# A change to a kernel

A Trainium2 kernel in raw Bass. Each change is traced through the code before it is run; then its result is given, and at the end why.

## The inputs

From the reference program:

~~~python
kernel_name = 'mk_seq_preln_d1_jaxref_r8_92be91'
_drawn_inputs = setup_inputs
def setup_inputs(seed: int=0):
    np.random.seed(seed)
    _w = jnp.asarray
    def _L0_attn_setup():
        import jax, jax.numpy as jnp
        import numpy as np
        B, L, D = (2, 256, 256)
        H, HK = (32, 8)
        HD = D // H
        W = 128
        key = jax.random.key(seed)
        ks = jax.random.split(key, 5)
        s = 1.0 / np.sqrt(D).astype(np.float32)
        return {'x': jax.random.normal(ks[0], (B, L, D), jnp.float32), 'wq': jax.random.normal(ks[1], (D, D), jnp.float32) * s, 'wk': jax.random.normal(ks[2], (D, HK * HD), jnp.float32) * s, 'wv': jax.random.normal(ks[3], (D, HK * HD), jnp.float32) * s, 'wo': jax.random.normal(ks[4], (D, D), jnp.float32) * s}
    _L0_attn_in = _L0_attn_setup()
    def _L0_ffn_setup():
        import jax, jax.numpy as jnp
        import numpy as np
        E, TOPK, H, I, NSH = (8, 2, 256, 640, 2)
        B, S = (2, 128)
        key = jax.random.key(seed)
        ks = jax.random.split(key, 8)
        sc = 0.02
        return {'x': jax.random.normal(ks[0], (B, S, H), dtype=jnp.float32), 'w_router': jax.random.normal(ks[1], (E, H), dtype=jnp.float32), 'wg': jax.random.normal(ks[2], (E, I, H), dtype=jnp.float32) * sc, 'wu': jax.random.normal(ks[3], (E, I, H), dtype=jnp.float32) * sc, 'wd': jax.random.normal(ks[4], (E, H, I), dtype=jnp.float32) * sc, 'sg': jax.random.normal(ks[5], (NSH, I, H), dtype=jnp.float32) * sc, 'su': jax.random.normal(ks[6], (NSH, I, H), dtype=jnp.float32) * sc, 'sd': jax.random.normal(ks[7], (NSH, H, I), dtype=jnp.float32) * sc}
    _L0_ffn_in = _L0_ffn_setup()
    _d = {'L0_attn_x': _L0_attn_in['x'], 'L0_attn_wq': _L0_attn_in['wq'], 'L0_attn_wk': _L0_attn_in['wk'], 'L0_attn_wv': _L0_attn_in['wv'], 'L0_attn_wo': _L0_attn_in['wo'], 'L0_ffn_w_router': _L0_ffn_in['w_router'], 'L0_ffn_wg': _L0_ffn_in['wg'], 'L0_ffn_wu': _L0_ffn_in['wu'], 'L0_ffn_wd': _L0_ffn_in['wd'], 'L0_ffn_sg': _L0_ffn_in['sg'], 'L0_ffn_su': _L0_ffn_in['su'], 'L0_ffn_sd': _L0_ffn_in['sd']}
    _x0 = _d['L0_attn_x']
    _d['L0_attn_x'] = jax.random.normal(jax.random.fold_in(jax.random.key(seed), 1), (2, 1024, 256), dtype=_x0.dtype)
    del _x0
    return _d
def setup_inputs(seed=0):
    import zlib
    import numpy as np
    out = dict(_drawn_inputs(seed))
    spreads = {}
    factors = {'L0_ffn_w_router': 3.41, 'L0_ffn_wg': 2.991, 'L0_ffn_wu': 2.963, 'L0_ffn_wd': 2.961}
    for name, (base, spread) in spreads.items():
        noise = np.random.default_rng([zlib.crc32(name.encode()), seed]).standard_normal(out[name].shape)
        drawn = base * np.exp(spread * noise) if base else spread * noise
        out[name] = jnp.asarray(drawn.astype(out[name].dtype))
    for name, factor in factors.items():
        out[name] = (out[name] * factor).astype(out[name].dtype)
    return out
~~~

## The kernel

This version passes the check below. Parts that the changes do not touch are left out, as marked.

~~~python
from contextlib import ExitStack
import numpy as np
import concourse.bass as bass
from concourse import mybir
P = 128
B, L, D = 2, 1024, 256
T = B * L
NT = T // P
H, KV, HD = 32, 8, 8
REP = H // KV
BAND = 128
E, TOPK, I, NSH = 8, 2, 640, 2
KD = D // P
KI = I // P
NC = 4
CT = T // NC
TPC = CT // P
NG = B * KV
# ... lines 19 to 24 left out
PARTS = 3
ROWS = PARTS * PARTS * HD
SHIFT_ROWS = 2
PARTNERS = (3, 2, 2)
PAIR_ROWS = HD * sum(PARTNERS)
HALF = P // 2
# ... lines 31 to 46 left out
QC, KT = L // 512, L // P
# ... lines 48 to 54 left out
def tiles_of(a):
    masked = [2 * a, 2 * a - 1 if a else 2, 2 * a + 1]
    return masked + [kt for kt in range(KT) if kt not in masked]
UNIT = [(a, kt) for a in range(QP) for kt in tiles_of(a)]
UNITS = len(UNIT)
def source_of(a):
    return a * KT
def below_of(a):
    return a * KT + 1
def own_of(a):
    return a * KT + 2
# ... lines 66 to 72 left out
def buffers():
    buf, turn = [], [0, 1, 2]
    for k in range(UNITS):
        if k % KT == 3 and k // KT in (1, 3):
# ... lines 77 to 89 left out
def value_order():
    order, at = [], [[] for _ in range(UNITS)]
    for a in range(QP):
        x = a * KT
        for j, units in ((x + 3, (x + 1, x + 3)), (x + 6, (x,)), (x + 7, (x + 2, x + 4)), (x + 9, (x + 5, x + 6)), (x + 11, (x + 7,))):
            order += units
            back, j = divmod(j, UNITS)
# ... lines 97 to 104 left out
VALUE_NO, VALUES_AT = value_order()
# ... lines 106 to 112 left out
def build(nc, x, wq, wk, wv, wo, wr, wexp, wsh, out):
    q_scr = nc.dram_tensor("q_scr", [PARTS, NG, HD, REP * L], BF16).ap()
    k_scr = nc.dram_tensor("k_scr", [PARTS, NG * HD, L], BF16).ap()
    shift_scr = nc.dram_tensor("shift_scr", [NG, SHIFT_ROWS, REP * KT, P], BF16).ap()
    w_scr = nc.dram_tensor("w_scr", [E * BLOCKS, P, 2, BW], F32).ap()
    o_scr = nc.dram_tensor("o_scr", [QC, NG, REP, 2 * HD, CT], F32).ap()
    xn_scr = nc.dram_tensor("xn_scr", [T + P, D], F32).ap()
    ctx = ExitStack()
    with ctx:
        def sb(name, shape, dt=F32):
            return ctx.enter_context(nc.sbuf_tensor(name, shape, dt))[tuple(slice(None) for _ in shape)]
        def sem(name):
            return ctx.enter_context(nc.semaphore(name))
        xres = sb("xres", [P, NT, D])
        ident = sb("ident", [P, P])
        stats = sb("stats", [P, TPC, 6])
        meanvar = sb("meanvar", [P, TPC, 2])
        rstd = sb("rstd", [P, TPC])
        wo_sb = sb("wo_sb", [P, KD, D])
        wr_sb = sb("wr_sb", [P, KD, E])
        logits = sb("logits", [P, NT, E])
        rt = sb("rt", [P, 10, NT, E])
        per_t = sb("per_t", [P, 8, NT])
        per_e = sb("per_e", [P, 6, E])
        token_less_T = sb("token_less_T", [P, NT])
        slot_w = sb("slot_w", [P, NTILE])
        slot_from = sb("slot_from", [P, NTILE], I32)
        slot_to = sb("slot_to", [P, NTILE], I32)
        slot_f = sb("slot_f", [P, NTILE])
        row_no = sb("row_no", [P, NTILE])
        column = sb("column", [P, P])
        now_from = sb("now_from", [P, 2], I32)
        now_to = sb("now_to", [P, 2], I32)
        tile_ef = sb("tile_ef", [P, NTILE])
        tile_slot = sb("tile_slot", [P, NTILE], I32)
        tile_need = sb("tile_need", [P, NTILE], I32)
        tile_after = sb("tile_after", [P, NTILE], I32)
        tile_first = sb("tile_first", [P, NTILE])
        adds_before = sb("adds_before", [P, NTILE])
        last_pairs = sb("last_pairs", [P, 1], I32)
        tile_end = sb("tile_end", [P, E], I32)
        steps = sb("steps", [P, NTILE])
        tile_starts = sb("tile_starts", [P, NTILE + 1])
        prio = sb("prio", [P, NT, E])
# ... lines 157 to 162 stand in the diff
        WSLOT = 2 * WEXP
        ARENA = 29952
        fence = sb("fence", [P, 2 * WSLOT + ARENA])
        start = nc.sbuf_base - 4 * (2 * WSLOT + ARENA)
        def at(name, shape, dt, word):
            return nc.alloc_sbuf_tensor_at(name, shape, dt, offset=start + 4 * word)[tuple(slice(None) for _ in shape)]
        wr_all = at("wr_all", [P, WSLOTS, BLOCKS, 2, BW], F32R, 0)
# ... lines 170 to 173 left out
        hsh = at("hsh", [P, HR, 2, CT], F32R, 2 * WSLOT + HSH)
        w_staged = wr_all[:, 1, 1:3]
        parts = at("parts", [P, 2, 3, PARTS, CT], BF16, 0)
# ... lines 177 to 182 left out
        prob = carve(RING * REP * QW).rearrange("p (c h q) -> p c h q", c=RING, h=REP)
        ring_end = top[0]
        top[0] = 0
        xn1 = carve(2 * TPC * D).rearrange("p (s t d) -> p s t d", s=2, d=D)
        x1T = carve(2 * KD * CT).rearrange("p (s k t) -> p s k t", s=2, k=KD)
        rem = carve(2 * 3 * CT).rearrange("p (s m t) -> p s m t", s=2, m=3)
        assert top[0] <= ring_end
        top[0] = 0
        gqst = carve(REP * L // 2).bitcast(BF16).rearrange("p (h q) -> p h q", h=REP)
        gkst = carve(L // 2).bitcast(BF16)
        top[0] = WSLOT
        xnc = carve(TPC * D).rearrange("p (t d) -> p t d", d=D)
        xTc = carve(KD * CT).rearrange("p (k t) -> p k t", k=KD)
# ... lines 196 to 202 left out
        pos_hot = [xres[:, TPC:3 * TPC, :].rearrange("p t d -> p (t d)").rearrange("p (t q) -> p t q", t=NT),
                   carve(NT * P).rearrange("p (t q) -> p t q", t=NT)]
        top[0] = HSH + HR * 2 * CT
        gsh = carve(2 * CT).rearrange("p (s t) -> p s t", s=2)
        hsf = carve(2 * CT).rearrange("p (s t) -> p s t", s=2)
        top[0] = ring_end
        wq_sb = carve(KD * D).rearrange("p (k n) -> p k n", k=KD)
        wk_sb = carve(KD * KV * HD).rearrange("p (k n) -> p k n", k=KD)
        wv_sb = carve(KD * KV * HD).rearrange("p (k n) -> p k n", k=KD)
        after_w = top[0]
        bandmask = carve((2 * KT - 1) * P)
        maxjunk = carve(2 * L).rearrange("p (s k) -> p s k", s=2)
        after_masks = top[0]
        top[0] = ring_end
        numer = carve(KD * CT).rearrange("p (k t) -> p k t", k=KD)
        denom = carve(KD * CT).rearrange("p (k t) -> p k t", k=KD)
# ... lines 219 to 223 left out
        vaug = carve(NG * KT * 32).rearrange("p (g t c) -> p g t c", g=NG, t=KT)
        vst = carve(2 * KT * 32).rearrange("p (s t c) -> p s t c", s=2, t=KT)
        qst = carve(2 * REP // 2 * L // 2).bitcast(BF16).rearrange("p (s h q) -> p s h q", s=2, h=REP // 2)
        kst = carve(2 * L // 2).bitcast(BF16).rearrange("p (s k) -> p s k", s=2)
        rowmax = carve(REP * KT)
        headsum = carve(2 * 32 // 2).bitcast(BF16).rearrange("p (w c) -> p w c", w=2)
        squares = carve(2 * 3 * CT // 2).bitcast(BF16).rearrange("p (s m t) -> p s m t", s=2, m=3)
        norms = carve(NC)
# ... lines 232 to 235 left out
        ones_row = carve(P)
        shift = carve(SHIFT_ROWS * P // 2).bitcast(BF16).rearrange("p (a q) -> p a q", a=SHIFT_ROWS)
        zero = carve(D)
        assert top[0] <= ARENA - QC * 512
        top[0] = ARENA - QC * 512
        osb = carve(QC * 512).rearrange("p (s q) -> p s q", s=QC)
        xsb = xres[:, 0:2, :]
# ... lines 243 to 249 left out
        ps = ctx.enter_context(nc.psum_tensor("ps", [P, 8, 512], F32))[:, :, :]
        w_in, const = sem("w_in"), sem("const")
        dve_step, pool_step = sem("dve_step"), sem("pool_step")
        a_xn, a_tp, a_xT, a_proj, a_v, a_vsb = (sem(n) for n in ("a_xn", "a_tp", "a_xT", "a_proj", "a_v", "a_vsb"))
        a_p0, a_rem, a_p1, a_p2 = (sem(n) for n in ("a_p0", "a_rem", "a_p1", "a_p2"))
        qk_stored = [sem("qk_stored0"), sem("qk_stored1")]
        shift_stored = sem("shift_stored")
        m_in, m_scores, m_free, m_t, m_shift = (sem(n) for n in ("m_in", "m_scores", "m_free", "m_t", "m_shift"))
        m_step = sem("m_step")
        st_in = [sem("st_in0"), sem("st_in1")]
        s_ready, s_free, masked, p_free, acc_free = (sem(n) for n in ("s_ready", "s_free", "masked", "p_free", "acc_free"))
        v_staged, merged, keep_ready = sem("v_staged"), sem("merged"), sem("keep_ready")
        o_stored = [sem("o_stored0"), sem("o_stored1")]
        c_in, c_oT, c_proj, c_xn, c_kept, c_tp = (sem(n) for n in ("c_in", "c_oT", "c_proj", "c_xn", "c_kept", "c_tp"))
        c_xT, c_xTc, c_lg, c_lsb = (sem(n) for n in ("c_xT", "c_xTc", "c_lg", "c_lsb"))
        r_exp, r_sel, r_rank, r_hot, r_table, r_tiles, r_index = (sem(n) for n in (
            "r_exp", "r_sel", "r_rank", "r_hot", "r_table", "r_tiles", "r_index"))
        w_raw, w_stored = [sem("w_raw0"), sem("w_raw1")], [sem("w_stored0"), sem("w_stored1")]
        w_hi, w_split, w_ready = sem("w_hi"), sem("w_split"), sem("w_ready")
        w_loaded = [sem(f"w_loaded{n}") for n in range(WSLOTS)]
        c_xlo, s_hi, s_split, e_xlo, e_hThi, r_pos, r_pos_hot, r_place = (sem(n) for n in (
            "c_xlo", "s_hi", "s_split", "e_xlo", "e_hThi", "r_pos", "r_pos_hot", "r_place"))
        s_gu, s_act, s_hid, s_down, s_out = (sem(n) for n in ("s_gu", "s_act", "s_hid", "s_down", "s_out"))
        e_in = [sem("e_in0"), sem("e_in1")]
        e_tx, e_xT, e_gu, e_act, e_hid, e_th, e_hT, e_mm, e_y = (sem(n) for n in (
            "e_tx", "e_xT", "e_gu", "e_act", "e_hid", "e_th", "e_hT", "e_mm", "e_y"))
# ... lines 276 to 281 stand in the diff
        x_in = [sem(f"x_in{c}") for c in range(NC)]
        a_sq, a_norm, u_norm, u_top, u_root, u_row, u_bias, u_flag = (sem(n) for n in (
            "a_sq", "a_norm", "u_norm", "u_top", "u_root", "u_row", "u_bias", "u_flag"))
        u_shift, u_step, a_normax = sem("u_shift"), sem("u_step"), sem("a_normax")
        band_ready = sem("band_ready")
        N_FIRST = 4
        N_CONST = 13
        A_LN = 2 * TPC + 1 + TPC - 1
        A_DVE = A_LN
        C_DVE = 4 + TPC + 2 * TPC + 1 + TPC - 1
# ... lines 292 to 295 left out
        def wait_apart(eng, what, value):
            eng.wait_ge(what, value)
            eng.sem_inc(apart, 1)
        def layernorm(eng, src, dst, base, n0, xn_done, round_):
            n = n0
            for t in range(TPC):
                nc.vector.bn_stats(stats[:, t, :], src(t)).then_inc(dve_step, 1)
                n += 1
            for t in range(TPC):
                wait_apart(eng, dve_step, base + n0 + t + 1)
                nc.vector.bn_aggr(meanvar[:, t, :], stats[:, t, :]).then_inc(dve_step, 1)
                n += 1
            eng.wait_ge(dve_step, base + n)
            nc.vector.tensor_scalar(rstd[:, :], meanvar[:, :, 1], EPS, None, ALU.add).then_inc(ln_var, 1)
            eng.wait_ge(ln_sd, round_)
            nc.vector.reciprocal(rstd[:, :], rstd[:, :]).then_inc(dve_step, 1)
            n += 1
            eng.wait_ge(dve_step, base + n)
            for t in range(TPC):
                last = nc.vector.tensor_scalar(dst(t), src(t), meanvar[:, t, 0:1], rstd[:, t:t + 1],
                                               ALU.subtract, ALU.mult)
                if t < TPC - 1:
# ... lines 318 to 321 left out
        LEAST_PAIRS = TOPK * T // P // 2
        def for_pairs(eng, ahead, body):
            pairs = eng.value_load(last_pairs[0:1, 0:1], min_val=LEAST_PAIRS - 2, max_val=NTILE // 2 - 2)
            with eng.Fori(0, LEAST_PAIRS - ahead) as i:
                body(i)
            with eng.Fori(LEAST_PAIRS - ahead, NTILE // 2 - ahead) as i:
# ... lines 328 to 348 stand in the diff
                                 q_scr[:, ds(n, 1)].rearrange("a o d x -> (o d) a x")).then_inc(m_in, 16)
                    sp.dma_start(gkst[r * 24:(r + 1) * 24, :],
                                 k_scr[r, ds(n * HD, HD), :].unsqueeze(1).to_broadcast([HD, PARTS, L])) \
# ... lines 352 to 358 stand in the diff
                            .then_inc(st_in[s], 16)
                        sp.dma_start(kst[r0:r0 + m * HD, s, :],
# ... lines 361 to 373 stand in the diff
                    sp.wait_ge(const, N_CONST)
                    for n in range(2):
                        load_stack(n, n)
# ... lines 377 to 383 stand in the diff
            sp.wait_ge(u_flag, 1)
            with sp.If(sp.value_load(flag[0:1, 0:1], min_val=0, max_val=1) > 0):
                for qc in range(QC):
                    sp.wait_ge(qk_stored[qc], B * QK_STORE + FIRST)
                with sp.Fori(0, NG) as n:
                    sp.wait_ge(m_scores, n * (REP * KT) + FIRST)
                    load_all_products(n)
                    sp.wait_ge(m_shift, n + 1 + FIRST)
                    sp.dma_start(shift_scr[ds(n, 1)].rearrange("o a r q -> r (o a) q"), shift[0:REP * KT, :, :]) \
# ... lines 393 to 407 stand in the diff
            def store_acc(n, qc):
                sp.wait_ge(acc_free, n * QC + (2 + qc + 1))
                for h in range(REP):
                    sp.dma_start(o_scr[qc, ds(n, 1), h, :, :].rearrange("o r t -> (o r) t"),
                                 osb[32 * h:32 * h + 2 * HD, qc, :]).then_inc(o_stored[qc], 16)
            def load_raw(n, blocks, first):
# ... lines 414 to 440 left out
            for qc in range(QC):
                sp.wait_ge(qk_stored[qc], B * QK_STORE + FIRST)
# ... lines 443 to 448 left out
            def load_sums(c):
                b, qc = divmod(c, QC)
                for k in range(KD):
                    for part, dst in ((0, numer), (1, denom)):
                        n0 = b * KV + k * (KV // 2)
                        sp.dma_start(dst[:, k, :], o_scr[qc, n0:n0 + KV // 2, :, part * HD:(part + 1) * HD, :]
                                     .rearrange("n h d t -> (n h) d t")).then_inc(c_in, 16)
            sp.wait_ge(o_stored[0], 16 * REP * KV + FIRST)
            load_sums(0)
            group_io(NG - 1, 1, False, False, False)
            for c in range(1, NC):
                b, qc = divmod(c, QC)
                sp.wait_ge(o_stored[qc], 16 * REP * KV * (b + 1) + FIRST)
# ... lines 462 to 464 left out
            for qc in range(QC):
                sp.wait_ge(o_stored[qc], 16 * REP * NG + FIRST)
            for p in range(2):
                sp.wait_ge(w_stored[p], 16 * SPLIT_PAIRS + FIRST)
            def load_expert(e):
# ... lines 470 to 474 left out
                sp.sem_inc(w_ready, 1)
            load_expert(0)
            def store_rows(c):
                sp.wait_ge(s_out, c * TPC + TPC + FIRST)
                sp.dma_start(out[c * CT:(c + 1) * CT, :].rearrange("(t p) d -> p t d", p=P),
                             xres[:, c * TPC:(c + 1) * TPC, :]).then_inc(row_out[c], 16)
            for c in range(NC - 1):
                store_rows(c)
            sp.wait_ge(c_lsb, NC + FIRST)
            sp.wait_ge(c_kept, 16 * NC + FIRST)
# ... lines 485 to 489 left out
            store_rows(NC - 1)
# ... lines 491 to 500 left out
        def _(pool):
            n = [0]
            def step(ins):
                n[0] += 1
                ins.then_inc(pool_step, 1)
                pool.wait_ge(pool_step, n[0])
            step(nc.gpsimd.memset(ident[:, :], 0.0))
            nc.gpsimd.affine_select(out=ident[:, :], in_=ident[:, :], compare_op=ALU.not_equal, fill=1.0, base=0,
                                    pattern=[[-1, P]], channel_multiplier=1).then_inc(ident_ready, 1)
            nc.gpsimd.memset(zero[:, :], 0.0).then_inc(zero_ready, 1)
            pool.wait_ge(zero_ready, 1)
            for p, rows in enumerate((xn_scr, out)):
                pool.dma_start(rows[T:T + P, :], zero).then_inc(e_added[p], 16)
            step(nc.gpsimd.memset(headsum[:, :, :], 1.0))
            for w, rows in enumerate((REP * HD, HD)):
                step(nc.gpsimd.affine_select(out=headsum[:, w, :], in_=headsum[:, w, :], compare_op=ALU.is_ge, fill=0.0,
                                             base=0, pattern=[[-rows, 32]], channel_multiplier=1))
# ... lines 518 to 527 stand in the diff
                                    pattern=[[1, P]], channel_multiplier=-1).then_inc(const, 1)
            nc.gpsimd.memset(onesb[:, :], 1.0).then_inc(const, 1)
            nc.gpsimd.iota(steps[:, :], [[1, NTILE]], base=0, channel_multiplier=0,
                           allow_small_or_imprecise_dtypes=True).then_inc(const, 1)
            nc.gpsimd.memset(tile_first[:, :], 1.0).then_inc(const, 1)
            nc.gpsimd.iota(adds_before[:, :].rearrange("p (i a) -> p i a", a=2), [[16, NTILE // 2], [16, 2]], base=0,
                           channel_multiplier=0, allow_small_or_imprecise_dtypes=True).then_inc(const, 1)
            nc.gpsimd.iota(row_no[:, :], [[0, NTILE]], base=0, channel_multiplier=1,
                           allow_small_or_imprecise_dtypes=True).then_inc(const, 1)
            nc.gpsimd.iota(column[:, :], [[1, P]], base=0, channel_multiplier=0,
                           allow_small_or_imprecise_dtypes=True).then_inc(const, 1)
            nc.gpsimd.iota(token_less_T[:, :], [[P, NT]], base=-T, channel_multiplier=1,
                           allow_small_or_imprecise_dtypes=True).then_inc(const, 1)
            nc.gpsimd.iota(tile_starts[:, :], [[P, NTILE + 1]], base=0, channel_multiplier=0,
                           allow_small_or_imprecise_dtypes=True).then_inc(const, 1)
            for p in range(2):
# ... lines 544 to 549 stand in the diff
                                         base=(KT - 1) * P, pattern=[[-1, wide]], channel_multiplier=1))
            nc.gpsimd.affine_select(out=bandmask[:, :], in_=bandmask[:, :], compare_op=ALU.is_ge, fill=0.0,
                                    base=BAND - (KT - 1) * P, pattern=[[1, wide]], channel_multiplier=-1) \
                .then_inc(band_ready, 1)
            for keep, own in ((keep_own, True), (keep_below, False)):
                step(nc.gpsimd.memset(keep[:, :], 1.0))
                nc.gpsimd.affine_select(out=keep[:, :], in_=keep[:, :], compare_op=ALU.is_ge if own else ALU.is_gt, fill=0.0,
                                        base=0, pattern=[[-1 if own else 1, P]], channel_multiplier=1 if own else -1) \
                    .then_inc(keep_ready, 1)
            def keep_part(dst, src, own):
                nc.gpsimd.affine_select(
                    out=dst, in_=src, compare_op=ALU.is_ge if own else ALU.is_gt, fill=0.0, base=0,
                    pattern=[[0, REP], [-1 if own else 1, P]], channel_multiplier=1 if own else -1).then_inc(masked, 1)
# ... lines 563 to 595 left out
            def add(j, i, p, n):
# ... lines 597 to 605 left out
                pool.sem_inc(y_free, 1)
            pool.wait_ge(c_kept, 16 * NC + FIRST)
# ... lines 608 to 615 left out
            for c in range(NC):
# ... lines 617 to 627 left out
        def _(act):
            act.sem_inc(s_free, BUFS)
# ... lines 630 to 632 left out
            def xT1_out(c):
                act.wait_ge(a_tp, c + 1)
                for k in range(KD):
                    nc.scalar.copy(x1T[:, c % 2, k, :], ps[:, k, :]).then_inc(a_xT, 1)
            def first_parts(c):
                qc = c % QC
                act.wait_ge(qk_stored[qc], c // QC * QK_STORE + FIRST)
                for m in range(3):
                    r = P if m < 2 else KV * HD
                    act.wait_ge(a_proj, c * 3 + m + 1)
                    nc.scalar.copy(parts[0:r, qc, m, 0, :], ps[0:r, 2 + m, :]).then_inc(a_p0, 1)
                    act.wait_ge(a_p0, c * 3 + m + 1)
# ... lines 645 to 650 stand in the diff
            xT1_out(0)
            root(2)
            for c in range(NC):
                first_parts(c)
                if c + 1 < NC:
# ... lines 656 to 663 stand in the diff
                    back, v = tenant_before(k, SLOT)
                    act.wait_ge(p_free, n * UNITS + (UNITS * (1 - back) + VALUE_NO[v] + 1))
                    act.wait_ge(s_ready, n * UNITS + (k + 1))
                    if k in MERGE_NO:
                        act.wait_ge(merged, n * NMERGE + (MERGE_NO[k] + 1))
                    score = ps[:, 2 * BUF[k]:2 * BUF[k] + 2, :]
                    if k == source_of(0):
                        nc.scalar.activation(prob[:, SLOT[k], :, 0:P],
                                             score.rearrange("p b (h q) -> p (b h) q", q=QW)[:, :, 0:P], ACT.Exp,
                                             scale=SCALE).then_inc(s_free, 1)
                    else:
                        nc.scalar.activation(prob[:, SLOT[k], :, :].rearrange("p h q -> p (h q)"),
                                             score.rearrange("p b x -> p (b x)"), ACT.Exp, scale=SCALE).then_inc(s_free, 1)
            def x2_out(c):
                act.wait_ge(c_tp, c + 1)
                for k in range(KD):
                    nc.scalar.copy(x2T[:, 0, k, ds(c * CT, CT)], ps[:, 6 + k, :]).then_inc(c_xT, 1)
                act.dma_start(xn_scr[ds(c * CT, CT), :].rearrange("(t p) d -> p t d", p=P), xnc).then_inc(c_kept, 16)
            STEPS = NSH * KI
            def shared(c, more):
                for q in range(STEPS):
# ... lines 685 to 688 left out
                    nc.scalar.copy(hsh[:, q % HR, 0, :], hsf[:, q % 2, :]).then_inc(s_hi, 1)
                    if more and q == 4:
                        root(c + (NC + 2))
                    if more and q == 7:
                        x2_out(c + 1)
            root(NC + 1)
            x2_out(0)
            with act.Fori(0, NC - 1) as c:
                shared(c, True)
            act.wait_ge(c_lsb, NC + FIRST)
            nc.scalar.activation(rt[:, 0, :, :], logits[:, :, :], ACT.Exp, scale=-1.0).then_inc(r_exp, 1)
            shared(NC - 1, False)
            def xT_out(j, p):
                act.wait_ge(e_tx, j + 1)
                nc.scalar.copy(xsT[:, p, 0], ps[:, 7, 0:D].rearrange("p (k t) -> p k t", k=KD)).then_inc(e_xT, 1)
            def hT_out(j, p):
                act.wait_ge(e_th, j + 1)
                nc.scalar.copy(hidT[:, p, 0].rearrange("p k t -> p (k t)"),
# ... lines 707 to 723 left out
            gate(j + 1, 1)
            hT_out(j + 1, 1)
        @block.vector
        def _(dve):
            dve.sem_inc(m_free, 2)
            dve.sem_inc(a_p1, 3)
# ... lines 730 to 737 stand in the diff
                for m in range(3):
                    r = P if m < 2 else KV * HD
                    dve.wait_ge(a_p0, c * 3 + m + 1)
                    nc.vector.tensor_tensor(rem[0:r, qc, m, :], ps[0:r, 2 + m, :], parts[0:r, qc, m, 0, :],
                                            ALU.subtract).then_inc(a_rem, 1)
                    dve.wait_ge(a_p1, c * 3 + (m + 1 + 3))
                    nc.vector.tensor_tensor(parts[0:r, qc, m, 2, :], rem[0:r, qc, m, :], parts[0:r, qc, m, 1, :],
                                            ALU.subtract).then_inc(a_p2, 1)
                dve.wait_ge(a_v, c + 1)
                nc.vector.tensor_copy(vaug[:, b * KV:(b + 1) * KV, qc * TPC:(qc + 1) * TPC, 0:HD],
                                      ps[:, 5, 0:TPC * KV * HD].rearrange("p (t g d) -> p g t d", t=TPC, g=KV)) \
# ... lines 749 to 753 left out
            dve.wait_ge(first_const, N_FIRST)
            for c in range(NC):
                last_parts(c)
                if c + 2 < NC:
                    norm1(c + 2)
            dve.wait_ge(a_p2, NC * 3)
            dve.wait_ge(a_normax, NC + FIRST)
            dve.wait_ge(const, N_CONST)
# ... lines 762 to 769 left out
            nc.vector.tensor_scalar(norm_row[0:1, 2:3], norm_row[0:1, 2:3], SCALE * SCALE * ROUNDING, 1e30,
                                    ALU.mult, ALU.min).then_inc(u_top, 1)
            dve.wait_ge(u_root, 1)
            nc.vector.tensor_scalar(norm_row[0:1, 4:5], norm_row[0:1, 3:4], BOUNDED, None, ALU.is_le).then_inc(u_step, 1)
            dve.wait_ge(u_step, 3)
            nc.vector.tensor_scalar(flag[0:1, :], norm_row[0:1, 4:5], -1.0, 1.0, ALU.mult, ALU.add).then_inc(u_flag, 1)
# ... lines 776 to 781 stand in the diff
            with dve.If(dve.value_load(flag[0:1, 0:1], min_val=0, max_val=1) > 0):
                dve.wait_ge(band_ready, 1)
                with dve.Fori(0, NG) as g:
                    for q in range(REP * KT):
                        wait_apart(dve, m_scores, g * (REP * KT) + (q + 1) + FIRST)
                        w0 = (KT - 1 - q % KT) * P
                        nc.vector.tensor_tensor_reduce(
                            out=maxjunk[:, q % 2, :], in0=ps[:, 2 * (q % 2):2 * (q % 2) + 2, :].rearrange("p b n -> p (b n)"),
                            in1=bandmask[:, w0:w0 + L], scale=1.0, scalar=-3.0e38, op0=ALU.add, op1=ALU.max,
# ... lines 791 to 793 left out
                    nc.vector.tensor_scalar(shift[0:REP * KT, 0, :], ps[0:REP * KT, 7, 0:P], -1.0, None, ALU.mult) \
                        .then_inc(m_step, 1)
                    dve.wait_ge(m_step, g + 1)
                    nc.vector.scalar_tensor_tensor(out=shift[0:REP * KT, 1, :], in0=ps[0:REP * KT, 7, 0:P], scalar=-1.0,
                                                   in1=shift[0:REP * KT, 0, :], op0=ALU.mult, op1=ALU.subtract) \
                        .then_inc(m_shift, 1)
            def stage_values(g, s):
                nc.vector.tensor_copy(vst[:, s, :, :], vaug[:, ds(g, 1), :, :].rearrange("p o t c -> p (o t) c")) \
                    .then_inc(v_staged, 1)
            def acc_out(g, qc):
                dve.wait_ge(p_free, g * UNITS + (UNITS + (qc + 1) * (UNITS // QC)))
                dve.wait_ge(o_stored[qc], g * (16 * REP) + FIRST)
                nc.vector.tensor_copy(osb[:, qc, :], ps[:, 6 + qc, :]).then_inc(acc_free, 1)
# ... lines 807 to 809 left out
            def merge_left(g, a):
                wait_apart(dve, s_ready, g * UNITS + (below_of(a) + 1))
                nc.vector.copy_predicated(half_of(below_of(a), False),
                                          keep_own[:, :].bitcast(I32).unsqueeze(1).to_broadcast([P, REP, P]),
                                          half_of(source_of(a), False)).then_inc(merged, 1)
            def merge_right(g, a):
# ... lines 816 to 818 left out
                nc.vector.copy_predicated(half_of(own_of(a), True),
                                          keep_below[:, :].bitcast(I32).unsqueeze(1).to_broadcast([P, REP, P]),
# ... lines 821 to 832 left out
            def shared_place(n, p):
                j, block = divmod(n * 2 + p - E * BLOCKS, BLOCKS)
# ... lines 835 to 855 left out
            def x_rows(c, t):
                return xres[:, ds(c * TPC + t, 1), :].rearrange("p o d -> p (o d)")
            first_base = base
            INVERT = 4
            def invert(c, i):
                if i == 0:
                    dve.wait_ge(c_in, c * 64 + 64)
                n = CT // INVERT
# ... lines 864 to 867 left out
            def new_rows(c):
                n = INVERT
                for t in range(TPC):
# ... lines 871 to 876 left out
                n = layernorm(dve, lambda t: x_rows(c, t), lambda t: xnc[:, t, :], c * C_DVE + first_base, n, c_xn,
                              c + (NC + 1))
                assert n == C_DVE, (n, C_DVE)
            def xT_copy(c):
# ... lines 881 to 884 left out
                nc.vector.tensor_tensor(x2T[:, 1, :, ds(c * CT, CT)], xTc, x2T[:, 0, :, ds(c * CT, CT)].bitcast(F32),
# ... lines 886 to 1005 left out
            def tiles():
                link(nc.vector.tensor_tensor(cmp, ends.unsqueeze(1).to_broadcast([P, NTILE, E]),
                                             steps[:, :].unsqueeze(2).to_broadcast([P, NTILE, E]), ALU.is_le))
# ... lines 1009 to 1025 left out
            def slot_rows(k):
                slot, w, tile_no, hot = (slot0, slot1)[k], (w1, w2)[k], wsum, tile_hot[k]
                over_tiles = lambda v, n: v.unsqueeze(2).to_broadcast([P, NT, n])
                link(nc.vector.tensor_tensor(from_tile, over_tiles(slot, NTILE + 1),
                                             tile_starts[:, :].unsqueeze(1).to_broadcast([P, NT, NTILE + 1]), ALU.is_ge))
# ... lines 1031 to 1036 left out
            def place_rows(k):
# ... lines 1038 to 1040 left out
                else:
                    dve.wait_ge(c_kept, 16 * NC + FIRST)
                dve.wait_ge(r_pos, k + 1)
                nc.vector.tensor_tensor(pos_hot[k], column[:, :].unsqueeze(1).to_broadcast([P, NT, P]),
                                        (slot0, slot1)[k].unsqueeze(2).to_broadcast([P, NT, P]), ALU.is_equal) \
# ... lines 1046 to 1058 left out
            shared(NC - 1, False, (select_second, weigh, count_rows, count_tiles_and_place,
# ... lines 1060 to 1095 left out
            y_out(j + 1, 1)
        @block.tensor
        def _(pe):
            def transpose_x(c):
                pe.wait_ge(a_xn, c + 1)
                for k in range(KD):
                    for t in range(TPC):
# ... lines 1103 to 1109 stand in the diff
            for c in range(NC):
                pe.wait_ge(a_xT, c * KD + KD)
                for m in range(3):
                    w = wq_sb[:, :, m * P:(m + 1) * P] if m < 2 else wk_sb
                    r = P if m < 2 else KV * HD
                    pe.wait_ge(a_p1, c * 3 + (m + 1))
                    for k in range(KD):
# ... lines 1117 to 1130 stand in the diff
                    last = nc.tensor.matmul(ps[32 * m:32 * m + 32, 6, :], headsum[:, m // 2, :],
                                            squares[:, c % QC, m, :], start=True, stop=True)
                last.then_inc(a_norm, 1)
            pe.wait_ge(u_norm, 1)
            nc.tensor.transpose(ps[0:1, 7, 0:96], norm[0:96, :], ident[0:96, 0:96]).then_inc(u_row, 1)
            pe.wait_ge(u_flag, 2)
# ... lines 1137 to 1145 stand in the diff
                        for qt in range(KT):
                            q = h * KT + qt
                            pe.wait_ge(m_free, n * (REP * KT) + (q + 1))
                            for half in range(2):
                                last = nc.tensor.matmul(ps[:, 2 * (q % 2) + half, :], gqst[0:ROWS, h, qt * P:(qt + 1) * P],
                                                        gkst[0:ROWS, half * 512:(half + 1) * 512], start=True, stop=True)
                            last.then_inc(m_scores, 1)
                    pe.wait_ge(m_free, n * (REP * KT) + (REP * KT + 2))
                    pe.wait_ge(m_shift, n + FIRST)
                    nc.tensor.transpose(ps[0:REP * KT, 7, 0:P], rowmax[:, :], ident[:, :]).then_inc(m_t, 1)
                pe.wait_ge(m_shift, NG + FIRST)
            def scores(n, s, turn, k):
                if k == 0:
                    pe.wait_ge(st_in[s], turn * PAIR_IN + PAIR_IN)
# ... lines 1160 to 1166 left out
                for half in range(2):
                    r0 = half * HALF
                    last = nc.tensor.matmul(ps[:, 2 * BUF[k] + half, :], kst[r0:r0 + HALF, s, kt * P:(kt + 1) * P],
                                            qst[r0:r0 + HALF, s, :, a * QW:(a + 1) * QW], start=True, stop=True)
                last.then_inc(s_ready, 1)
            def values(n, s, k):
                a, kt = UNIT[k]
                qc, no = a // 2, VALUE_NO[k]
# ... lines 1175 to 1180 left out
                if no % (UNITS // QC) == 0:
                    pe.wait_ge(acc_free, n * QC + (qc + 1))
                for h in range(REP):
                    last = nc.tensor.matmul(ps[32 * h:32 * h + 32, 6 + qc, a % 2 * QW:(a % 2 + 1) * QW], vst[:, s, kt, :],
                                            prob[:, SLOT[k], h, :], start=(no % KT == 0), stop=(no % KT == KT - 1))
# ... lines 1186 to 1197 left out
            SPILL = 1 + max(j for j in range(UNITS) if any(back for back, _ in VALUES_AT[j]))
            def group(n, s, turn):
                for j in range(SPILL, UNITS):
                    turn_of(n, s, turn, j, True, True)
                for j in range(SPILL):
                    turn_of(n + 1, 1 - s, turn + s, j, True, True)
            for k in range(LAG):
# ... lines 1205 to 1210 stand in the diff
            group(NG - 2, 0, NG // 2 - 1)
            for j in range(SPILL, UNITS):
                turn_of(NG - 1, 1, NG // 2 - 1, j, True, False)
            for j in range(SPILL):
                for back, k in VALUES_AT[j]:
                    if back:
                        values(NG - 1, 1, k)
            pe.wait_ge(acc_free, 2 + NG * QC)
            def project(c):
                pe.wait_ge(c_oT, c + 1)
                pe.wait_ge(c_lsb, c + FIRST)
                for t in range(TPC):
# ... lines 1223 to 1228 left out
            def transpose_rows(c):
                pe.wait_ge(c_xn, c + 1)
                for k in range(KD):
                    for t in range(TPC):
                        last = nc.tensor.transpose(ps[:, 6 + k, t * P:(t + 1) * P], xnc[:, t, k * P:(k + 1) * P],
                                                   ident[:, :])
                last.then_inc(c_tp, 1)
            def router(c):
                pe.wait_ge(c_xTc, c + 1)
                for t in range(TPC):
# ... lines 1239 to 1258 left out
            def shared_up(c, q):
                pe.wait_ge(s_hid, c * STEPS + max(q - 1, 0) + FIRST)
                for half in range(2):
                    o = half * I + (q % KI) * P
                    for k in range(KD):
                        for w, v in PRODUCTS:
                            last = nc.tensor.matmul(ps[:, 2 * (q % 2) + half, :], wr_all[:, q // KI, k, w, o:o + P],
                                                    x2T[:, v, k, ds(c * CT, CT)], start=(k == 0 and w + v == 0),
                                                    stop=(k == KD - 1 and (w, v) == PRODUCTS[-1]))
                last.then_inc(s_gu, 1)
            def shared_down(c, q):
                if q == 0:
                    pe.wait_ge(s_out, c * TPC + FIRST)
                pe.wait_ge(s_split, c * STEPS + (q + 1))
                o = (q % KI) * D
                for t in range(TPC):
# ... lines 1275 to 1303 left out
            with pe.Fori(0, NC - 1) as c:
                shared(c, True)
            shared(NC - 1, False)
            pe.wait_ge(r_tiles, 5)
            def routed_xT(j, p, half):
                pe.wait_ge(e_in[p], half * 16 + 16)
                pe.wait_ge(e_xlo, j + FIRST)
                for k in range(KD):
                    last = nc.tensor.transpose(ps[:, 7, k * P:(k + 1) * P], xsb[:, p, k * P:(k + 1) * P], ident[:, :])
                last.then_inc(e_tx, 1)
            PIECES = [(n0, min(512, 2 * I - n0)) for n0 in range(0, 2 * I, 512)]
# ... lines 1315 to 1362 left out
            def pair_of_tiles(i):
# ... lines 1364 to 1368 left out
                _, slot_3 = routed_rest(j + 1, 1, lambda: slot_2, i + 1, lambda: slot_tile(j + 3))
                routed_down(j + 1, 1, slot_1)
                routed_up_first(j + 3, 1, slot_3)
            pe.wait_ge(s_out, NC * TPC + FIRST)
# ... lines 1373 to 1404 left out
~~~

## The check

Each version is built for the chip and then run in the instruction-level simulator with its race detector on. The run must end, and the outputs must be finite and agree with the reference within bounds. A version can fail by a data race, a semaphore race, a deadlock, NaN or inf, wrong values, a read of memory that it has not written, or a refusal by the build. The simulator fills memory that was never written with NaN and refuses most reads of bytes that still belong to an earlier tile.

## Change 1, to the kernel above

~~~diff
--- before.py
+++ after.py
@@ -157,6 +157,7 @@
         selb = sb("selb", [P, NT, E], BF16)
         before = sb("before", [P, P], BF16)
         onesb = sb("onesb", [P, P], BF16)
+        exp_of_one = sb("exp_of_one", [P, 1])
         keep_own = sb("keep_own", [P, P])
         keep_below = sb("keep_below", [P, P])
         WEXP = BLOCKS * BW
@@ -276,6 +277,7 @@
         row_out = [sem(f"row_out{c}") for c in range(NC)]
         e_added = [sem("e_added0"), sem("e_added1")]
         y_free, now_ix = sem("y_free"), sem("now_ix")
+        shift_low, shift_high = sem("shift_low"), sem("shift_high")
         apart = sem("apart")
         ln_var, ln_sd = sem("ln_var"), sem("ln_sd")
         first_const, zero_ready, ident_ready = sem("first_const"), sem("zero_ready"), sem("ident_ready")
@@ -328,21 +330,31 @@
                 with eng.If(pairs > i + (ahead - 2)):
                     body(i)
             return pairs
+        q_rows = q_scr.rearrange("a n d (h l) -> a (n d h) l", l=L)
+        def store_parts(eng, c):
+            b, qc = divmod(c, QC)
+            for m in range(3):
+                eng.wait_ge(a_p2, c * 3 + m + 1)
+                r0, r = (b * (H * HD) + m * P, P) if m < 2 else (b * (KV * HD), KV * HD)
+                rows = (q_rows if m < 2 else k_scr)[:, r0:r0 + r, qc * CT:(qc + 1) * CT]
+                eng.dma_start(rows.rearrange("a r t -> r a t"), parts[0:r, qc, m, :, :]).then_inc(qk_stored[qc], 16)
         @block.sync
         def _(sp):
+            def load_rows(eng, t0, t1, c):
+                eng.dma_start(xres[:, t0:t1, :], x[t0 * P:t1 * P, :].rearrange("(t p) d -> p t d", p=P)) \
+                    .then_inc(x_in[c], 16)
+            load_rows(sp, 0, TPC // 2, 0)
             for one in (*qk_stored, m_scores, shift_stored, *o_stored, c_proj, c_kept, m_shift, s_hid, s_out, e_xT,
                         e_hid, e_hT, e_y, e_xlo, e_mm, *w_stored, a_vsb, a_normax, c_lsb):
                 sp.sem_inc(one, FIRST)
             sp.sem_inc(w_split, 2)
-            for c in range(NC):
-                sp.dma_start(xres[:, c * TPC:(c + 1) * TPC, :],
-                             x[c * CT:(c + 1) * CT, :].rearrange("(t p) d -> p t d", p=P)).then_inc(x_in[c], 16)
+            for c in range(1, NC):
+                load_rows(sp, c * TPC, (c + 1) * TPC, c)
             sp.wait_ge(zero_ready, 1)
             for n in range(2):
                 sp.dma_start(shift_scr[n * 8:(n + 1) * 8].rearrange("n a r q -> (n a r) q")
                              .rearrange("(p x) q -> p (x q)", p=P),
                              zero.bitcast(BF16)[:, 0:512]).then_inc(shift_stored, 16)
-            q_rows = q_scr.rearrange("a n d (h l) -> a (n d h) l", l=L)
             def load_all_products(n):
                 for r in range(PARTS):
                     sp.dma_start(gqst[r * 24:(r + 1) * 24, :, :],
@@ -352,7 +364,7 @@
                         .then_inc(m_in, 16)
             def load_stack(n, s):
                 for half in range(2):
-                    x0, r0 = half * (REP // 2 * L), half * HALF
+                    x0, r0 = half * (REP // 2 * L), half * HALF + SHIFT_ROWS
                     for r, m in enumerate(PARTNERS):
                         sp.dma_start(qst[r0:r0 + m * HD, s, :, :],
                                      q_scr[0:m, ds(n, 1), :, x0:x0 + REP // 2 * L].rearrange("a o d x -> (o d) a x")) \
@@ -361,13 +373,8 @@
                                      k_scr[r, ds(n * HD, HD), :].unsqueeze(1).to_broadcast([HD, m, L])) \
                             .then_inc(st_in[s], 16)
                         r0 += m * HD
-            for c in range(NC):
-                b, qc = divmod(c, QC)
-                for m in range(3):
-                    sp.wait_ge(a_p2, c * 3 + m + 1)
-                    r0, r = (b * (H * HD) + m * P, P) if m < 2 else (b * (KV * HD), KV * HD)
-                    rows = (q_rows if m < 2 else k_scr)[:, r0:r0 + r, qc * CT:(qc + 1) * CT]
-                    sp.dma_start(rows.rearrange("a r t -> r a t"), parts[0:r, qc, m, :, :]).then_inc(qk_stored[qc], 16)
+            for c in range(NC - 1):
+                store_parts(sp, c)
                 if c == QC - 1:
                     for n in range(QC):
                         sp.wait_ge(qk_stored[n], QK_STORE + FIRST)
@@ -377,7 +384,7 @@
             sp.wait_ge(shift_stored, 32 + FIRST)
             def load_shift(n, s):
                 for half in range(2):
-                    r0, n0 = half * HALF + PAIR_ROWS, half * (REP // 2 * KT)
+                    r0, n0 = half * HALF, half * (REP // 2 * KT)
                     sp.dma_start(qst[r0:r0 + SHIFT_ROWS, s, :, :],
                                  shift_scr[ds(n, 1), :, n0:n0 + REP // 2 * KT, :]
                                  .rearrange("o a (h t) q -> (o a) h (t q)", h=REP // 2)).then_inc(st_in[s], 16)
@@ -393,15 +400,19 @@
                         .then_inc(shift_stored, 16)
                 sp.wait_ge(shift_stored, 32 + 16 * NG + FIRST)
                 sp.wait_ge(m_scores, NG * REP * KT + FIRST)
+                sp.wait_ge(shift_low, 2)
+                sp.wait_ge(shift_high, 2)
                 load_shift(0, 0)
                 load_shift(1, 1)
             with sp.Else():
+                for s in range(2):
+                    sp.wait_ge(shift_low, s + 1)
+                    sp.wait_ge(shift_high, s + 1)
+                    sp.sem_inc(st_in[s], 32)
                 sp.wait_ge(u_bias, 1)
                 sp.dma_start(shift_scr[:, 0].rearrange("n r q -> n (r q)").rearrange("n (y x) -> n y x", x=512),
                              shift_fill).then_inc(shift_stored, 16)
                 sp.wait_ge(shift_stored, 48 + FIRST)
-                load_shift(0, 0)
-                load_shift(1, 1)
             def load_pair(n, s):
                 load_stack(n, s)
                 load_shift(n, s)
@@ -518,10 +529,6 @@
                 nc.gpsimd.affine_select(out=headsum[:, w, :], in_=headsum[:, w, :], compare_op=ALU.is_ge, fill=0.0,
                                         base=rows - 1, pattern=[[rows, 32]], channel_multiplier=-1) \
                     .then_inc(first_const, 1)
-            step(nc.gpsimd.memset(vaug[:, :, :, :], 0.0))
-            nc.gpsimd.memset(vaug[:, :, :, HD:2 * HD], 1.0).then_inc(first_const, 1)
-            nc.gpsimd.memset(qst[:, :, :, :].bitcast(F32), 0.0).then_inc(const, 1)
-            nc.gpsimd.memset(kst[:, :, :], 1.0).then_inc(const, 1)
             nc.gpsimd.memset(ones_row[:, :], 1.0).then_inc(const, 1)
             step(nc.gpsimd.memset(before[:, :], 1.0))
             nc.gpsimd.affine_select(out=before[:, :], in_=before[:, :], compare_op=ALU.is_gt, fill=0.0, base=0,
@@ -544,6 +551,9 @@
                 pool.wait_ge(e_added[p], 16)
             nc.gpsimd.iota(prio[:, :, :], [[0, NT], [-1, E]], base=E, channel_multiplier=0,
                            allow_small_or_imprecise_dtypes=True).then_inc(const, 1)
+            pool.wait_ge(a_xn, 2)
+            step(nc.gpsimd.memset(vaug[:, :, :, :], 0.0))
+            nc.gpsimd.memset(vaug[:, :, :, HD:2 * HD], 1.0).then_inc(first_const, 1)
             wide = (2 * KT - 1) * P
             step(nc.gpsimd.memset(bandmask[:, :], MASKED))
             step(nc.gpsimd.affine_select(out=bandmask[:, :], in_=bandmask[:, :], compare_op=ALU.is_gt, fill=0.0,
@@ -645,6 +655,8 @@
                     nc.scalar.activation(squares[0:r, qc, m, :], parts[0:r, qc, m, 0, :], ACT.Square).then_inc(a_sq, 1)
                     act.wait_ge(a_rem, c * 3 + m + 1)
                     nc.scalar.copy(parts[0:r, qc, m, 1, :], rem[0:r, qc, m, :]).then_inc(a_p1, 1)
+            act.dma_start(xres[:, TPC // 2:TPC, :], x[TPC // 2 * P:TPC * P, :].rearrange("(t p) d -> p t d", p=P)) \
+                .then_inc(x_in[0], 16)
             for dst, w in ((wq_sb, wq), (wk_sb, wk), (wv_sb, wv), (wo_sb, wo), (wr_sb, wr)):
                 act.dma_start(dst, w.rearrange("(k p) n -> p k n", p=P)).then_inc(w_in, 16)
             root(1)
@@ -656,8 +668,15 @@
                     xT1_out(c + 1)
                 if c + 2 < NC:
                     root(c + 3)
+            store_parts(act, NC - 1)
             act.wait_ge(u_top, 1)
             nc.scalar.activation(norm_row[0:1, 3:4], norm_row[0:1, 2:3], ACT.Sqrt).then_inc(u_root, 1)
+            act.wait_ge(const, N_CONST)
+            nc.scalar.activation(exp_of_one[0:1, :], ones_row[0:1, 0:1], ACT.Exp)
+            act.wait_ge(u_shift, 1)
+            for s in range(2):
+                nc.scalar.copy(qst[HALF:HALF + 1, s, :, :].rearrange("p h q -> p (h q)"),
+                               ps[HALF:HALF + 1, 7, 128:129].to_broadcast([1, REP // 2 * L])).then_inc(shift_high, 1)
             act.sem_inc(p_free, UNITS)
             for n in range(NG):
                 for k in EXP_NO:
@@ -730,8 +749,10 @@
             dve.sem_inc(acc_free, 2)
             dve.sem_inc(y_free, 1)
             nc.vector.memset(squares[KV * HD:P, :, 2, :], 0.0).then_inc(first_const, 1)
+            nc.vector.memset(qst[:, :, :, :].bitcast(F32), 0.0).then_inc(const, 1)
+            nc.vector.memset(kst[:, :, :], 1.0).then_inc(const, 1)
             def norm1(c):
-                dve.wait_ge(x_in[c], 16)
+                dve.wait_ge(x_in[c], 16 if c else 32)
                 layernorm(dve, lambda t: xres[:, c * TPC + t, :], lambda t: xn1[:, c % 2, t, :], c * A_LN, 0, a_xn, c + 1)
             def last_parts(c):
                 b, qc = divmod(c, QC)
@@ -776,6 +797,10 @@
             nc.vector.scalar_tensor_tensor(out=norm_row[0:1, 5:6], in0=norm_row[0:1, 3:4], scalar=-1.0 / SCALE,
                                            in1=norm_row[0:1, 4:5], op0=ALU.mult, op1=ALU.mult).then_inc(u_flag, 1)
             dve.wait_ge(u_shift, 1)
+            for s in range(2):
+                nc.vector.tensor_copy(qst[0:1, s, :, :].rearrange("p h q -> p (h q)"),
+                                      ps[0:1, 7, 128:129].to_broadcast([1, REP // 2 * L])).then_inc(shift_low, 1)
+            dve.wait_ge(shift_high, 2)
             nc.vector.tensor_copy(shift_fill, ps[:, 7, 128:129].to_broadcast([P, 512])).then_inc(u_bias, 1)
             base = NC * A_DVE
             dve.wait_ge(u_flag, 2)
@@ -1103,7 +1128,11 @@
                         last = nc.tensor.transpose(ps[:, k, t * P:(t + 1) * P], xn1[:, c % 2, t, k * P:(k + 1) * P],
                                                    ident[:, :])
                 last.then_inc(a_tp, 1)
+            def idle_turns(bank, n):
+                for _ in range(n):
+                    nc.tensor.transpose(ps[:, bank, 0:P], ident[:, :], ident[:, :])
             pe.wait_ge(ident_ready, 1)
+            idle_turns(7, 24)
             transpose_x(0)
             pe.wait_ge(first_const, N_FIRST)
             pe.wait_ge(w_in, 16 * 5)
@@ -1117,14 +1146,14 @@
                         last = nc.tensor.matmul(ps[0:r, 2 + m, :], w[:, k, :], x1T[:, c % 2, k, :],
                                                 start=(k == 0), stop=(k == KD - 1))
                     last.then_inc(a_proj, 1)
+                if c + 1 < NC:
+                    transpose_x(c + 1)
                 pe.wait_ge(a_vsb, c + FIRST)
                 for t in range(TPC):
                     for k in range(KD):
                         last = nc.tensor.matmul(ps[:, 5, t * 64:(t + 1) * 64], x1T[:, c % 2, k, t * P:(t + 1) * P],
                                                 wv_sb[:, k, :], start=(k == 0), stop=(k == KD - 1))
                 last.then_inc(a_v, 1)
-                if c + 1 < NC:
-                    transpose_x(c + 1)
                 pe.wait_ge(a_normax, c + FIRST)
                 pe.wait_ge(a_sq, c * 3 + 3)
                 for m in range(3):
@@ -1137,9 +1166,9 @@
             pe.wait_ge(const, N_CONST)
             nc.tensor.matmul(ps[:, 7, 128:129], ones_row[0:1, :], norm_row[0:1, 5:6], start=True, stop=True) \
                 .then_inc(u_shift, 1)
-            pe.wait_ge(u_bias, 1)
             pe.wait_ge(a_p2, NC * 3)
             with pe.If(pe.value_load(flag[0:1, 0:1], min_val=0, max_val=1) > 0):
+                pe.wait_ge(u_bias, 1)
                 with pe.Fori(0, NG) as n:
                     pe.wait_ge(m_in, n * STACK_IN + STACK_IN)
                     for h in range(REP):
@@ -1205,6 +1234,7 @@
                 scores(0, 0, 0, k)
             for j in range(SPILL):
                 turn_of(0, 0, 0, j, False, True)
+            pe.wait_ge(u_bias, 1)
             with pe.Fori(0, NG // 2 - 1) as it:
                 group(it * 2, 0, it)
                 group(it * 2 + 1, 1, it)
~~~

### Trace

1. The diff, in order.
- `exp_of_one`: new SBUF [P,1]. `shift_low`, `shift_high`: new semaphores.
- `store_parts(eng, c)` becomes shared. SP runs it for c=0..2, ACT for c=3; it touches `a_p2`, `qk_stored`, `parts`.
- Chunk 0 of x is split: SP loads tiles 0-1, ACT tiles 2-3, both on `x_in[0]`; DVE waits for 32.
- `load_stack` moves to rows 2.. of each half, `load_shift` to rows 0-1.
- The SP Else branch replaces two `load_shift` calls with `sem_inc(st_in[s], 32)`.
- Memsets of `qst`, `kst` go to DVE; the `vaug` memsets wait for `a_xn` 2 on Pool.
- ACT adds a dummy Exp and copies to row 64 of `qst`; DVE adds copies to row 0, then waits for `shift_high` 2.
- PE: 24 idle transposes in bank 7, `transpose_x(c+1)` before the V matmuls, and the `u_bias` wait moved into the If and after the prologue.

2. Space. The printed shapes and the arena are summed. Taking 3840 words for `WEXP` (2560 for gate and up, 1280 for down), the fence is 4*(15360+29952) = 181248 B. With NTILE about 40, the other tensors add about 30504 B: `xres` 16384, `rt` 5120, `wo_sb` 2048, the rest smaller. That gives about 211752 B, against about 208 KiB. The new tensor adds 4 B, or 32 B if padded, and padding of the older small tensors adds about 120 B. It fits. `start` is taken from `nc.sbuf_base` after the fence, so the arena moves with it.

3. Counts. `first_const`: headsum 2, vaug 1, squares 1, total 4 as in `N_FIRST`. `const` loses two Pool increments and gains two on DVE, so 13 stays. The last printed Pool `const` increment is `prio`, ahead of the `a_xn` wait.

4. Can the `a_xn` 2 wait close a cycle? The second layernorm needs `root(2)`, which follows `xT1_out(0)`, which needs `a_tp` 1. PE runs `transpose_x(0)` before `pe.wait_ge(first_const, N_FIRST)`. DVE's own `first_const` wait stands before the `last_parts` loop; that loop starts its norms at c+2, so norms 0 and 1 must be in the omitted lines before it. Pool therefore gets its 2. The `vaug` writes then precede DVE's copies through `first_const` 4.

5. Chunk 0 load. Two DMAs write disjoint tiles, `xres[:, 0:2]` and `xres[:, 2:4]`. The only printed wait is for the full 32, so no partial count can mislead it. The source rows are 0..255 and 256..511.

6. PE reorder at c=0, 1, 2. Does `transpose_x(c+1)` overwrite unread banks 0 and 1? PE has waited for `a_xT` c*2+2, so ACT's reads of both are complete. Does `xT1_out(c+1)` overwrite x1T slot (c+1)%2 while V of chunk c-1 reads it? ACT waits for `a_tp` c+2, raised after V(c-1) in PE order, and matmuls complete in order. Slot c%2, still needed by V(c), is different.
For the cycle: at c=1 PE waits for `a_xn` 3, the norm after `last_parts(0)`. That needs `a_v` 1 and the norm sums of c=0, issued in PE's previous trip, and `root(3)`, which follows `xT1_out(1)` and so `a_tp` 2, also issued in trip 0. At c=2 the same holds with `a_xn` 4, `a_v` 2 and `root(4)`. At c=3 there is no transpose. xn1 reuse by `norm1(c+2)` follows DVE's wait on `a_p0`, which comes after the projection of c and therefore after its transposes.

7. Idle transposes read `ident` after `ident_ready` and write bank 7 columns 0..127. Nothing else uses that bank then; the later `norm` transpose is PE's own and overwrites. Output [128,128] fp32 is legal in PSUM.

8. ACT's `store_parts(act, 3)` waits for `a_p2` 10, 11, 12. Those need `first_parts(3)`, already issued on ACT, plus DVE work. Its increments go to `qk_stored[1]`; the c=1 increments were all collected by `first_parts(3)`'s wait, so queues do not mix below a threshold. SP later waits for `B * QK_STORE + FIRST` before batch 1 needs the rows. The DMA is bf16 to bf16, allowed on HWDGE.

9. Row layout. Each half has 2 shift rows plus 8*(3+2+2)=56 product rows: rows 0-1 and 2-57, then 66-121. `kst` rows 0, 1, 64, 65 keep 1.0 from the memset. Rows 58-63 of `qst` are zero. In the bounded case row 0 and row 64 hold the constant in bf16, as a `shift_fill` load would, and rows 1 and 65 stay 0.0. The sum is unchanged.

10. Are the new operands legal? Row 0 is written by DVE at start partition 0, row 64 by ACT at start partition 64. The output is 2*1024 = 2048 bf16 elements in SBUF, and the broadcast is `REP // 2 * L` = 2048. The input is one fp32 PSUM word with step 0. The dummy Exp reads `ones_row` after `const` 13, and nobody reads `exp_of_one`.

11. Bank 7. Do DVE at partition 0 and ACT at 64 collide? The Trainium skill's PSUM page says different quadrants of one bank may be accessed together. DVE's all-partition read for `shift_fill` comes after `dve.wait_ge(shift_high, 2)`, so ACT has finished. PE's writer raised `u_shift`, which both waited for.

12. `st_in`. `load_stack` gives 2*3*2*16 = 192 and the added 32 makes 224, equal to what the two halves' shift DMAs gave. SP posts the 32 only after `shift_low` and `shift_high` reach s+1, so PE at 224 sees stack, row 0 and row 64. In the If branch SP waits for both copies before `load_shift` overwrites the rows.

13. PE without the early `u_bias`. Scores use banks 0-5. ACT and DVE reads of banks 2-4 end by `a_p2` 12; bank 5's copy stands before the DVE instruction that raises `u_flag` 2, and DVE is a strict FIFO. Bank 6's norm reads precede `u_norm`. With QW=256 and 32 units, the listed placements 24+9 and 24+11 wrap to j=1 and 3, so `SPILL` is 4. Prologue values at j=3 are units 1 and 3, a=0, qc=0: bank 6. Bank 7 starts with value 16, after the new `u_bias` wait. In the flagged branch PE waits before touching banks.

14. Does Exp into `prob` now overlap live data? Its overlays `rem`, `x1T`, `xn1` are finished by `a_p2` 12 and PE order. The DMA out of `shift_fill` may now run beside the prologue, which `shift_stored` 48 previously prevented. The line placing `shift_fill` is left out; if it lay in the ring this would be a race, but nothing printed puts it there. Later `load_shift` calls still follow `shift_stored` 48.

15. DVE's wait for `shift_high` needs ACT, which needs `u_shift`, `const` and `u_top`, all independent of `u_bias`. No cycle forms.

16. No fault was established. The riskiest new access is PE's read of `qst` rows 0 and 64 written by engines, closed by SP's waits on `shift_low` and `shift_high` before `sp.sem_inc(st_in[s], 32)`. The remaining doubt is the unseen place of `shift_fill`. The forecast is a pass.

Verdict before the run: it passes the check (chance of passing: 83 in 100).

### Result

The version passed the check. It also gave the right result on a Trainium2 chip.

## Why change 1 passed

A near version failed with a semaphore race:

~~~text
SemaphoreRace: SP (I-201) waits for semaphore $195 shift_rows >= 2, which can be met by DVE (I-3515) (incremented it to 1), DVE (I-3516) (incremented it to 2) and also by Activation (I-1554) (incremented it to 3), Activation (I-1555) (incremented it to 4): on hardware the wait may pass after either.
~~~

From that version to this one:

~~~diff
--- before.py
+++ after.py
@@ -278,5 +278,5 @@
         e_added = [sem("e_added0"), sem("e_added1")]
         y_free, now_ix = sem("y_free"), sem("now_ix")
-        shift_rows = sem("shift_rows")
+        shift_low, shift_high = sem("shift_low"), sem("shift_high")
         apart = sem("apart")
         ln_var, ln_sd = sem("ln_var"), sem("ln_sd")
@@ -401,10 +401,12 @@
                 sp.wait_ge(shift_stored, 32 + 16 * NG + FIRST)
                 sp.wait_ge(m_scores, NG * REP * KT + FIRST)
-                sp.wait_ge(shift_rows, 4)
+                sp.wait_ge(shift_low, 2)
+                sp.wait_ge(shift_high, 2)
                 load_shift(0, 0)
                 load_shift(1, 1)
             with sp.Else():
                 for s in range(2):
-                    sp.wait_ge(shift_rows, 2 * s + 2)
+                    sp.wait_ge(shift_low, s + 1)
+                    sp.wait_ge(shift_high, s + 1)
                     sp.sem_inc(st_in[s], 32)
                 sp.wait_ge(u_bias, 1)
@@ -675,5 +677,5 @@
             for s in range(2):
                 nc.scalar.copy(qst[HALF:HALF + 1, s, :, :].rearrange("p h q -> p (h q)"),
-                               ps[HALF:HALF + 1, 7, 128:129].to_broadcast([1, REP // 2 * L])).then_inc(shift_rows, 1)
+                               ps[HALF:HALF + 1, 7, 128:129].to_broadcast([1, REP // 2 * L])).then_inc(shift_high, 1)
             act.sem_inc(p_free, UNITS)
             for n in range(NG):
@@ -798,6 +800,6 @@
             for s in range(2):
                 nc.vector.tensor_copy(qst[0:1, s, :, :].rearrange("p h q -> p (h q)"),
-                                      ps[0:1, 7, 128:129].to_broadcast([1, REP // 2 * L])).then_inc(shift_rows, 1)
-            dve.wait_ge(shift_rows, 4)
+                                      ps[0:1, 7, 128:129].to_broadcast([1, REP // 2 * L])).then_inc(shift_low, 1)
+            dve.wait_ge(shift_high, 2)
             nc.vector.tensor_copy(shift_fill, ps[:, 7, 128:129].to_broadcast([P, 512])).then_inc(u_bias, 1)
             base = NC * A_DVE
~~~

The easiest place to break is the hand-over of the constant rows of `qst` to PE. Row 0 is written by DVE and row 64 (`HALF`) by ACT, once for each s, and nothing orders the two engines against each other. SP stands in for the old shift loads with `sp.sem_inc(st_in[s], 32)`, and PE starts scores on that count. Each writer therefore has its own semaphore, and SP waits for both: `sp.wait_ge(shift_low, s + 1)` and `sp.wait_ge(shift_high, s + 1)`. Each count has one in-order source, so s+1 means that this row of slot s is written.

The near version shared `shift_rows` and waited for `2 * s + 2`. Its message says that a wait for 2 can be met by DVE's two increments and also by Activation's two. That wait could pass with both DVE rows written and row 64 of slot 0 still zero. This rule, that a wait must not be met by alternative increments that are ordered neither after the wait nor after the increments it counted, fits the message.

The two copies also read bank 7 together, at partitions 0 and 64. The PSUM page allows different quadrants of one bank at the same time. DVE's read of all partitions comes only after `dve.wait_ge(shift_high, 2)`, when ACT's reads are complete.

The trace in hindsight. The forecast was right. Step 12 decided it, with step 11 for the bank: it ties the 32 to both rows and recounts 192 + 32 = 224. It never asked whether different increments could meet one of the waits, which is the fault that the near version shows, so the main risk is closed only in part. Step 2 rests on assumed values of `WEXP` and `NTILE`. Step 4 places two norms in left-out lines, and step 13 takes QW=256 and 32 units. Step 14 left the place of `shift_fill` open; the pass shows that the simulator found no race on it in this run.

To carry over. When an added hand-over collects rows written by two engines that nothing orders, check for each intermediate wait which engine's increments can reach its value; a partial count of one semaphore shared by both does not show that each has finished its part.
